# A change to a kernel

A Trainium2 kernel in raw Bass. Each change is traced through the code before it is run; then its result is given, and at the end why.

## The inputs

From the reference program:

~~~python
kernel_name = 'mk_early_fusion_embed_d1_tok_img1024_r4_794f15'
~~~

The reference program's inputs, by name, type and shape:

~~~text
x: float32 [16, 3, 96, 96]
x_txt: int32 [16, 32]
L0_tok_W: float32 [256, 768]
L0_tok_b: float32 [256]
L0_txt_weight_l: float32 [32000, 128]
L0_txt_weight_r: float32 [128, 256]
L0_attn_W_q: float32 [256, 1024]
L0_attn_W_k: float32 [256, 1024]
L0_attn_W_v: float32 [256, 1024]
L0_attn_W_gate: float32 [256, 1024]
L0_attn_b_gate: float32 [1024]
L0_attn_W_o: float32 [1024, 256]
L0_ffn_Wg: float32 [256, 8]
L0_ffn_W1: float32 [8, 256, 512]
L0_ffn_b1: float32 [8, 512]
L0_ffn_W2: float32 [8, 512, 256]
L0_ffn_b2: float32 [8, 256]
~~~

## The kernel

This version passes the check below. Parts that the changes do not touch are left out, as marked.

~~~python
from contextlib import ExitStack
import numpy as np
import concourse.bass as bass
from concourse import mybir
F32 = mybir.dt.float32
F32R = mybir.dt.float32r
I32 = mybir.dt.int32
U32 = mybir.dt.uint32
ALU = mybir.AluOpType
ACT = mybir.ActivationFunctionType
AX_X = mybir.AxisListType.X
P = 128
B, NP, NT = 16, 36, 32
T = NP + NT
TOK = B * T
D, PD = 256, 768
KE = 128
VOCAB = 32000
H, DK = 16, 64
HP = H // 2
E, FH = 8, 512
DC, PC, FC = D // P, PD // P, FH // P
HALF = TOK // 2
GB = 4
G = B // GB
GT = GB * T
# ... lines 27 to 35 left out
VT = -(-TOK // P)
VC = -(-VT // 2)
VTAIL = TOK - (VT - 1) * P
IT = HP // 2
def score_parts(g):
    end, at, parts = GT * (g + 1), 0, []
    for r, t0 in ((2 * g, GT * g), (2 * g + 1, P * (2 * g + 1)), (2 * g + 2, P * (2 * g + 2))):
# ... lines 43 to 49 left out
WF = DC * FH
EP = 3
RT = -(-TOK // P)
DUP = RT * P - TOK
PICKS = 2
# ... lines 55 to 62 stand in the diff
UNROLL = 2 * XG
assert (NB - 6) % UNROLL == 0
EARLY_W = 6
def build(nc, x_idx, patches, w_tok, b_tok, w_l, w_r, w_attn, w_v, w_o, w_gate, w_1, w_2, b_1, b_2, out, xrows, yrows):
    with ExitStack() as ctx:
        def sem(name):
            return ctx.enter_context(nc.semaphore(name))
        cursor = [16512]
        def sb(name, shape, dt=F32, at=None):
            c = cursor if at is None else at
            t = nc.alloc_sbuf_tensor_at(name, shape, dt, offset=c[0])
            c[0] += -(-int(np.prod(shape[1:])) * 4 // 32) * 32
            assert c[0] <= nc.sbuf_usable_end
            return t
        hT = sb("hT", [P, DC, TOK])
# ... lines 78 to 81 left out
        oT = sb("oT", [P, HP, TOK])
        wo = sb("wo", [P, HP, D])
# ... lines 84 to 86 left out
        ident = sb("ident", [P, P])
        mean_w = sb("mean_w", [P, P])
        ones = sb("ones", [P, 1])
        eps = sb("eps", [P, 1])
# ... lines 91 to 93 left out
        ok_col = sb("ok_col", [P, 1])
# ... lines 95 to 117 stand in the diff
        idx_u = sb("idx_u", [P, G], U32)
# ... lines 119 to 145 left out
        over = [start_w]
        w1 = sb("w1", [P, E, WF], at=over)
        w1lo = nc.alloc_sbuf_tensor_at("w1lo", [P, E, WF], F32R, offset=start_w)
        assert EARLY_W * WF * 4 <= start - start_w
        yin = nc.alloc_sbuf_tensor_at("yin", [P, PICKS, RT, D], F32, offset=start_w)
# ... lines 151 to 153 left out
        b2 = sb("b2", [P, E, D], at=over)
# ... lines 155 to 175 stand in the diff
        token = sb("token", [P, NB], at=over)
        spare = sb("spare", [P, NB], at=over)
        gather_u = sb("gather_u", [P, NB], U32, at=over)
        scatter_u = sb("scatter_u", [P, NB], U32, at=over)
        passed = sb("passed", [P, NB, E], at=over)
# ... lines 181 to 190 left out
        xc = sb("xc", [P, 2, DC, HALF])
        over = [start]
# ... lines 193 to 199 left out
        ps = ctx.enter_context(nc.psum_tensor("ps", [P, 8, 512], F32))
# ... lines 201 to 207 left out
        def squares(c):
            return oT[:, DC * c:DC * (c + 1), 0:HALF]
        def rstd(c):
# ... lines 211 to 226 stand in the diff
        s_const = sem("s_const")
        s_gt_mm, s_gt = sem("s_gt_mm"), sem("s_gt")
        s_patch_mm, s_text_mm, s_emb, s_txt = sem("s_patch_mm"), sem("s_text_mm"), sem("s_emb"), sem("s_txt")
        s_mean, s_xc, s_sq, s_var, s_std = sem("s_mean"), sem("s_xc"), sem("s_sq"), sem("s_var"), sem("s_std")
        s_rstd, s_xn, s_xnhi, s_xnlo = sem("s_rstd"), sem("s_xn"), sem("s_xnhi"), sem("s_xnlo")
        s_wload = [sem("s_wload0"), sem("s_wload1")]
        s_whi, s_wlo = sem("s_whi"), sem("s_wlo")
        s_proj, s_exp, s_u, s_scan, s_ku = sem("s_proj"), sem("s_exp"), sem("s_u"), sem("s_scan"), sem("s_ku")
        s_uok, s_qraw, s_a, s_qa = sem("s_uok"), sem("s_qraw"), sem("s_a"), sem("s_qa")
# ... lines 236 to 248 stand in the diff
        s_tx, s_xt, s_up, s_hb, s_th, s_hr, s_dn, s_yb = (
            sem(n) for n in ("s_tx", "s_xt", "s_up", "s_hb", "s_th", "s_hr", "s_dn", "s_yb"))
        s_gw, s_gset, s_gproj, s_gread, s_gterm, s_gbc, s_gdone = (
            sem(n) for n in ("s_gw", "s_gset", "s_gproj", "s_gread", "s_gterm", "s_gbc", "s_gdone"))
        s_link, s_link2, s_first, s_causal = sem("s_link"), sem("s_link2"), sem("s_first"), sem("s_causal")
        block = ctx.enter_context(nc.Block())
        def early(n, count):
            return isinstance(n, int) and n < count
# ... lines 257 to 267 left out
        def _(sp):
# ... lines 269 to 288 left out
            for hp in range(1, HP):
# ... lines 290 to 295 left out
                if hp <= EARLY_W:
                    sp.dma_start(w1[:, hp - 1], w_1[:, hp - 1]).then_inc(s_w1, 16)
            sp.wait_ge(s_ok, 1)
            in_range = sp.value_load(ok_sum[0:1, 0:1], min_val=0, max_val=P)
            with sp.If(in_range < P):
                with sp.Fori(0, HP) as hp:
                    sp.wait_ge(s_gdone, hp + 1)
                    sp.dma_start(gw[:], w_attn[bass.ds(hp, 1)].rearrange("o p n -> (o p) n")
# ... lines 304 to 321 stand in the diff
                for i in range(PICKS):
                    at = i * TOK + min(r0 * P, TOK - P)
                    sp.dma_start(yin[:, i, r0:r1],
# ... lines 325 to 342 left out
        def _(pe):
# ... lines 344 to 381 left out
            def keep_warm(n, bank):
                for _ in range(n):
                    pe.matmul(ps[:, bank, :], mean_w[:], first[:, 0:512], start=True, stop=True)
# ... lines 385 to 409 left out
            def value_tiles(j, bank):
                for q in range(2 if j < VC - 1 else 1):
                    r = 2 * j + q
                    w = P if r < VT - 1 else VTAIL
                    tok = slice(r * P, r * P + w)
# ... lines 415 to 420 left out
            def values(k, j):
                pe.wait_ge(s_wvlo, k + 1)
                pe.wait_ge(s_vev, VC * k + j)
                value_tiles(j, 6)
# ... lines 425 to 435 stand in the diff
                        k = slice(DK * h, DK * (h + 1))
                        last = pe.matmul(ps[:, bank + h, at:at + t1 - t0], kU[par][k, r * P:(r + 1) * P],
                                         qA[par][k, t0:t1], start=True, stop=True)
                last.then_inc(s_pmm, 1)
            def mix(a, par, g, bank=7):
                pe.wait_ge(s_p, 4 * a + g + 1)
                pe.wait_ge(s_vev, VC * (a // 2) + g + 2)
                if early(a, HP) and a == HP - 1 and g:
                    pe.wait_ge(s_o, 4 * a + g - 1)
                elif not (early(a, 1) and g == 0):
                    pe.wait_ge(s_o, 4 * a + g)
                new = GT * g
                for r, t0, t1, at in PARTS[g]:
                    for lo, hi in ((t0, min(new, t1)), (max(new, t0), t1)):
                        for h in range(2 if lo < hi else 0):
                            last = pe.matmul(ps[DK * h:DK * (h + 1), bank, lo - GT * g:hi - GT * g],
                                             vt[(a // 2) % 2][:, r, par * P + DK * h:par * P + DK * (h + 1)],
                                             pb[g % 2][:, h, at + lo - t0:at + hi - t0],
                                             start=r == 2 * g, stop=r == 2 * g + 2)
                    new = max(new, t1)
                last.then_inc(s_omm, 1)
# ... lines 457 to 499 left out
            pe.wait_ge(s_const, 6)
# ... lines 501 to 504 left out
            for hp in range(1, HP):
# ... lines 506 to 518 stand in the diff
                    pe.wait_ge(s_gdone, hp + 1)
# ... lines 520 to 535 left out
                        last.then_inc(s_gbc, 1)
# ... lines 537 to 616 stand in the diff
                pe.wait_ge(s_gx[buf], count)
                if not early(b, 2):
# ... lines 619 to 655 left out
            def block_step(b, par, buf=None, count=None):
                up(b + 1, 1 - par)
# ... lines 658 to 696 stand in the diff
            up(1, 1)
# ... lines 698 to 712 left out
        def _(act):
# ... lines 714 to 767 left out
            def evacuate_o(a, g, bank=7):
                act.wait_ge(s_omm, 4 * a + g + 1)
                act.activation(oT[:, a, g * GT:(g + 1) * GT], ps[:, bank, 0:GT], ACT.Copy
                               ).then_inc(s_o, 1)
# ... lines 772 to 816 left out
            for hp in range(1, HP):
                if hp == 1 or (hp % 2 == 0 and hp // 2 + 1 < IT):
                    split_values(hp // 2 + 1)
# ... lines 820 to 826 stand in the diff
                    act.wait_ge(s_gdone, hp + 1)
                    act.activation(bneg[0][:], gw[:, WA:WA + 1], ACT.Copy, scale=-1.0).then_inc(s_gset, 1)
# ... lines 829 to 833 left out
            act.wait_ge(s_ok, 1)
# ... lines 835 to 852 stand in the diff
                act.wait_ge(s_th, b + 1)
                if not early(b, 2):
                    act.wait_ge(s_dn, b - 1)
                for j in range(FC):
                    col = b1[:, bass.ds(e, 1), j:j + 1].rearrange("p o n -> p (o n)")
                    last = act.activation(hr[par][:, j * P:(j + 1) * P], ps[:, 3 + par, j * P:(j + 1) * P], ACT.Relu,
# ... lines 859 to 892 stand in the diff
            relu(1, 1)
# ... lines 894 to 899 left out
        def _(dve):
            links = [0]
            def link(ins):
                links[0] += 1
                ins.then_inc(s_link, 1)
                dve.wait_ge(s_link, links[0])
# ... lines 906 to 963 left out
            def mask(a, g, bank=4):
                dve.wait_ge(s_pmm, 4 * a + g + 1)
                if not (early(a, 1) and g < 2):
                    dve.wait_ge(s_omm, 4 * a + g - 1)
                keep = causal[:, PAT[g]:PAT[g] + PW[g]].bitcast(U32).unsqueeze(1).to_broadcast([P, 2, PW[g]])
                dve.tensor_tensor(pb[g % 2][:, :, 0:PW[g]].bitcast(U32), ps[:, bank:bank + 2, 0:PW[g]].bitcast(U32), keep,
                                  ALU.bitwise_and).then_inc(s_p, 1)
# ... lines 971 to 1001 left out
            for hp in range(1, HP):
                pair_step(hp, hp % 2)
# ... lines 1004 to 1012 stand in the diff
                dve.wait_ge(s_qa, 2 * HP)
                dve.tensor_tensor(gx[:], xnhi[:].bitcast(F32), xnlo[:].bitcast(F32), ALU.add)
# ... lines 1015 to 1048 left out
            in_range = dve.value_load(ok_sum[0:1, 0:1], min_val=0, max_val=P)
# ... lines 1050 to 1157 stand in the diff
                    dve.wait_ge(s_up, b - 1)
                dve.tensor_copy(xthi[par][:], ps[:, 7 * par, 0:D]).then_inc(s_xthi, 1)
# ... lines 1160 to 1182 left out
            dve.wait_ge(s_owner, 1)
# ... lines 1184 to 1187 left out
            copy_h(1, 1)
# ... lines 1189 to 1194 stand in the diff
            add_b2(NB - 1, 1)
            dve.wait_ge(s_share, 1)
# ... lines 1197 to 1207 stand in the diff
        def _(pool):
            pool.memset(ident[:], 0.0).then_inc(s_const, 1)
            pool.memset(mean_w[:], 1.0 / D).then_inc(s_const, 1)
            pool.memset(eps[:], LN_EPS).then_inc(s_const, 1)
            pool.memset(ones[:], 1.0).then_inc(s_const, 1)
            pool.wait_ge(s_const, 4)
# ... lines 1214 to 1264 left out
            for hp in range(1, HP):
                if hp % 2 == 0 and hp // 2 + 1 < IT:
                    split_values(hp // 2 + 1)
                pair_step(hp, hp % 2, tail=hp == HP - 1)
# ... lines 1269 to 1311 stand in the diff
                                        out_offset=bass.IndirectOffsetOnAxis(ap=scatter_u[:, b:b + 1], axis=0),
# ... lines 1313 to 1319 stand in the diff
            for b in range(NB):
                if b + XG + 2 < NB:
                    gather(b + XG + 2)
                scatter(b)
def kernel(x, x_txt, L0_tok_W, L0_tok_b, L0_txt_weight_l, L0_txt_weight_r, L0_attn_W_q, L0_attn_W_k, L0_attn_W_v,
# ... lines 1325 to 1330 left out
    def rows(w, n):
        w = a(w)
        return w.reshape(n, P, w.shape[-1]).transpose(1, 0, 2)
# ... lines 1334 to 1352 left out
    nc = bacc.Bacc("TRN2", target_bir_lowering=False, num_devices=1)
# ... lines 1354 to 1360 stand in the diff
    return got.reshape(B, T, D)
~~~

## The check

Each version is built for the chip and then run in the instruction-level simulator with its race detector on. The run must end, and the outputs must be finite and agree with the reference within bounds. A version can fail by a data race, a semaphore race, a deadlock, NaN or inf, wrong values, a read of memory that it has not written, or a refusal by the build. The simulator fills memory that was never written with NaN and refuses most reads of bytes that still belong to an earlier tile. The race detector takes semaphore waits and drains, with what follows from them, as order. Queue order serves between TensorE's matmuls and transposes, except in the row-tile case below; on another engine it does not order a compute instruction's write after an earlier compute instruction's read, whatever the distance. It also counts as data races, when nothing orders them, two engines on one PSUM bank and 32-partition quadrant, reads included; two matmuls from different row tiles of one tiling mode into one bank and quadrant; and two Pool instructions in which different Q7 cores both read or both write the same 16 partitions, the cores being counted from each operand's start partition. A wait on an engine's compute instruction covers its earlier compute instructions. Most reads of SBUF or PSUM bytes last written under another tensor's name are refused, padding included.

## Change 1, to the kernel above

~~~diff
--- before.py
+++ after.py
@@ -55,8 +55,7 @@
 A = PICKS * RT
 NB = (PICKS * TOK - E) // P + E
 BN = -(-TOK // P)
-XQ = -(-HALF // P)
-XTAIL = HALF - (XQ - 1) * P
+OPB = (0, 1, 2, 3, 5)
 XG = 3
 NY = 4
 COMB = ((0, 3), (3, 6), (6, 8), (8, 9))
@@ -95,23 +94,24 @@
         ok_sum = sb("ok_sum", [1, 1], I32)
         b1 = sb("b1", [P, E, FC])
         wg = sb("wg", [P, DC, E])
-        tri = sb("tri", [P, P])
-        expert_no = sb("expert_no", [P, PICKS, RT, E])
-        seg = sb("seg", [P, E, A])
+        tri = sb("tri", [P, P], F32R)
+        ones_m = sb("ones_m", [P, P], F32R)
+        expert_no = sb("expert_no", [P, RT, PICKS, E])
         steps = sb("steps", [P, E, BN])
         block_start = sb("block_start", [P, NB])
         block_no = sb("block_no", [P, NB, E])
         place = sb("place", [P, P])
-        row_no = sb("row_no", [P, PICKS, RT])
+        row_no = sb("row_no", [P, RT, PICKS])
         ones_e = sb("ones_e", [P, E])
         spare_no = sb("spare_no", [P, NB])
-        lgT = sb("lgT", [E, TOK])
-        lg = sb("lg", [P, RT, E])
+        top = sb("top", [P, RT, E])
+        topi = sb("topi", [P, RT, E], U32)
+        low = sb("low", [P, RT, E])
         pr = sb("pr", [P, RT, E])
-        top = sb("top", [P, RT, 8])
-        topi = sb("topi", [P, RT, 8], U32)
-        topf = sb("topf", [P, RT, 8])
-        rs = sb("rs", [P, 3, RT])
+        rs = sb("rs", [P, 2, RT])
+        share = sb("share", [P, RT, PICKS])
+        blocks = sb("blocks", [P, 1 + E])
+        before = sb("before", [P, E])
         idx_i = sb("idx_i", [P, G], I32)
         idx_f = sb("idx_f", [P, G])
         idx_n = sb("idx_n", [P, G])
@@ -155,21 +155,22 @@
         hrow = sb("hrow", [P, RT, D], at=over)
         cursor[0] = max(cursor[0], over[0])
         over = [at_xn]
-        xrow = sb("xrow", [P, 2, XQ, D], at=over)
+        xrow = sb("xrow", [P, RT, D], at=over)
+        xT = [sb(f"xT{i}", [P, D], at=over) for i in range(2)]
+        pick = sb("pick", [P, RT, PICKS, E], F32R, at=over)
+        spread = [sb(f"spread{i}", [P, 6], at=over) for i in range(2)]
+        moments = sb("moments", [P, RT, 2], at=over)
+        std = sb("std", [P, RT], at=over)
+        rstd_r = sb("rstd_r", [P, RT], at=over)
         assert over[0] <= start_o
         over = [start_o]
-        share = sb("share", [P, PICKS, RT], at=over)
-        pick = sb("pick", [P, PICKS, RT, E], at=over)
-        total = sb("total", [P, E, A], at=over)
-        upto = sb("upto", [P, E, A], at=over)
         more = sb("more", [P, E, BN], at=over)
-        blocks = sb("blocks", [P, 3, E], at=over)
         pos_e = sb("pos_e", [P, A, E], at=over)
         pos = sb("pos", [P, A], at=over)
         pos_i = sb("pos_i", [P, A], I32, at=over)
         place_of = sb("place_of", [P, A], at=over)
+        place_i = sb("place_i", [P, A], I32, at=over)
         border = sb("border", [P, A], at=over)
-        in_block = sb("in_block", [P, A, NB], at=over)
         at_place = sb("at_place", [P, A, P], F32R, at=over)
         entry = sb("entry", [P, A, NB], F32R, at=over)
         table = sb("table", [P, NB], at=over)
@@ -211,16 +212,10 @@
             return oT[:, 2 * DC + c, 0:HALF]
         def deviation_at(c):
             return oT[:, 2 * DC + 2 + c, 0:HALF]
-        def squares_of(g):
-            return oT[:, DC * (g % 2):DC * (g % 2 + 1), 0:GT]
-        def rstd_of(g):
-            return oT[:, 2 * DC + g % 2, 0:GT]
-        def centred(g):
-            return xc[:, g // 2, :, (g % 2) * GT:(g % 2 + 1) * GT]
-        def std_of(g):
-            return oT[:, 2 * DC + 2 + g % 2, 0:GT]
-        def group(t, g):
-            return t[:, :, g * GT:(g + 1) * GT]
+        def token0(r):
+            return min(r * P, TOK - P)
+        def last_group(r):
+            return (token0(r) + P - 1) // GT
         s_idx_in, s_idx, s_gath = sem("s_idx_in"), sem("s_idx"), sem("s_gath")
         s_emb_in = [sem(f"s_emb_in{i}") for i in range(EP + 1)]
         s_wr, s_wo, s_wg = sem("s_wr"), sem("s_wo"), sem("s_wg")
@@ -236,13 +231,14 @@
         s_vmm, s_vev, s_pmm, s_p, s_omm, s_o = (sem(n) for n in ("s_vmm", "s_vev", "s_pmm", "s_p", "s_omm", "s_o"))
         s_wv, s_wvhi, s_wvlo = sem("s_wv"), sem("s_wvhi"), sem("s_wvlo")
         s_okcol, s_okmm, s_ok, s_way = sem("s_okcol"), sem("s_okmm"), sem("s_ok"), sem("s_way")
-        s_womm, s_h2 = sem("s_womm"), sem("s_h2")
-        s_rows_mm, s_rows, s_xrows, s_out = sem("s_rows_mm"), sem("s_rows"), sem("s_xrows"), sem("s_out")
+        s_op, s_mom, s_std2, s_norm, s_hrow = (sem(n) for n in ("s_op", "s_mom", "s_std2", "s_norm", "s_hrow"))
+        s_turn, s_xT, s_lgmm, s_pick, s_count = (sem(n) for n in ("s_turn", "s_xT", "s_lgmm", "s_pick", "s_count"))
+        s_xrows, s_out = sem("s_xrows"), sem("s_out")
         s_yin, s_comb = [sem(f"s_yin{i}") for i in range(len(COMB))], sem("s_comb")
         s_scat = [sem(f"s_scat{i}") for i in range(NY)]
-        s_lgmm, s_lgt, s_lgtok, s_prob, s_exps = (sem(n) for n in ("s_lgmm", "s_lgt", "s_lgtok", "s_prob", "s_exps"))
-        s_pick, s_count, s_share, s_off, s_place, s_entry, s_tabmm, s_owner, s_tab = (
-            sem(n) for n in ("s_pick", "s_count", "s_share", "s_off", "s_place", "s_entry", "s_tabmm", "s_owner", "s_tab"))
+        s_prob, s_exps, s_share, s_place, s_tabmm, s_owner, s_tab = (
+            sem(n) for n in ("s_prob", "s_exps", "s_share", "s_place", "s_tabmm", "s_owner", "s_tab"))
+        s_w1late = sem("s_w1late")
         s_w1, s_w2, s_bias, s_w1hi, s_w1lo, s_xthi = (
             sem(n) for n in ("s_w1", "s_w2", "s_bias", "s_w1hi", "s_w1lo", "s_xthi"))
         s_gx = [sem(f"s_gx{i}") for i in range(XG)]
@@ -304,18 +300,16 @@
                                  ).then_inc(s_gw, 16)
             sp.wait_ge(s_way, 1)
             sp.wait_ge(s_o, 4 * HP)
-            sp.dma_start(w1[:, EARLY_W:], w_1[:, EARLY_W:]).then_inc(s_w1, 16)
+            sp.dma_start(w1[:, EARLY_W:], w_1[:, EARLY_W:]).then_inc(s_w1late, 16)
             sp.dma_start(w2[:], w_2).then_inc(s_w2, 16)
             sp.dma_start(b2[:], b_2.to_broadcast([P, E * D])).then_inc(s_bias, 16)
-            def rows(dram, t, c, done):
-                at = c * HALF
-                sp.dma_start(dram[at:at + (XQ - 1) * P].rearrange("(q p) d -> p q d", p=P), t[:, c, 0:XQ - 1]
-                             ).then_inc(done, 16)
-                sp.dma_start(dram[at + (XQ - 1) * P:at + HALF], t[0:XTAIL, c, XQ - 1]).then_inc(done, 16)
-            for c in range(2):
-                sp.wait_ge(s_rows, 3 + c)
-                rows(xrows, xrow, c, s_xrows)
-            sp.wait_ge(s_xrows, 64)
+            for r in range(RT):
+                sp.wait_ge(s_norm, r + 1)
+                p0 = DUP if r == RT - 1 else 0
+                for i in range(PICKS):
+                    at = i * TOK + token0(r)
+                    sp.dma_start(xrows[at + p0:at + P], xrow[p0:P, r]).then_inc(s_xrows, 16)
+            sp.wait_ge(s_xrows, 16 * PICKS * RT)
             for i in range(NY):
                 sp.wait_ge(s_scat[i], 16 * len(range(i, NB, NY)))
             for n, (r0, r1) in enumerate(COMB):
@@ -425,11 +419,7 @@
             def pair_scores(a, par, g, bank=4):
                 pe.wait_ge(s_qa, 2 * a + 1 + g // 2)
                 pe.wait_ge(s_ku, 2 * a + 2)
-                if early(a, HP) and a == HP - 1 and g:
-                    pe.wait_ge(s_p, 4 * a + g - 1)
-                    pe.wait_ge(s_o, 4 * a)
-                    pe.wait_ge(s_vev, VC * IT)
-                elif not (early(a, 1) and g == 0):
+                if not (early(a, 1) and g == 0):
                     pe.wait_ge(s_p, 4 * a + g)
                 for r, t0, t1, at in PARTS[g]:
                     for h in range(2):
@@ -506,13 +496,36 @@
                 pair_step(hp)
             mix(HP - 2, 0, G - 1)
             pe.wait_ge(s_okcol, 1)
+            pe.wait_ge(s_vev, VC * IT)
+            pe.matmul(ps[0:1, 6, 0:1], ok_col[:, 0:1], ones[:, 0:1], start=True, stop=True).then_inc(s_okmm, 1)
+            def out_part(r, a0, a1):
+                tok, bank = slice(token0(r), token0(r) + P), OPB[r % len(OPB)]
+                if a0 == 0:
+                    if r >= len(OPB):
+                        pe.wait_ge(s_hrow, r - len(OPB) + 1)
+                    for m in range(DC):
+                        pe.matmul(ps[:, bank, m * P:(m + 1) * P], hT[:, m, tok], ident[:], start=(m == 0), stop=False)
+                for a in range(a0, a1):
+                    last = pe.matmul(ps[:, bank, 0:D], oT[:, a, tok], wo[:, a, :], start=False, stop=(a == HP - 1))
+                if a1 == HP:
+                    last.then_inc(s_op, 1)
+            pe.wait_ge(s_wo, 16)
             pe.wait_ge(s_qraw, 2 * HP)
-            pe.matmul(ps[0:1, 0, 0:1], ok_col[:, 0:1], ones[:, 0:1], start=True, stop=True).then_inc(s_okmm, 1)
-            for g in range(G):
-                pair_scores(HP - 1, 1, g, bank=4 + 2 * (g % 2))
-                if g:
-                    mix(HP - 1, 1, g - 1, bank=3 - (g - 1) % 2)
-            mix(HP - 1, 1, G - 1, bank=3 - (G - 1) % 2)
+            pe.wait_ge(s_o, 4 * (HP - 2) + 2)
+            out_part(0, 0, HP - 1)
+            pair_scores(HP - 1, 1, 0)
+            out_part(1, 0, HP - 1)
+            mix(HP - 1, 1, 0, bank=6)
+            pair_scores(HP - 1, 1, 1)
+            out_part(2, 0, 4)
+            mix(HP - 1, 1, 1, bank=7)
+            pair_scores(HP - 1, 1, 2)
+            out_part(2, 4, HP - 1)
+            out_part(3, 0, 2)
+            mix(HP - 1, 1, 2, bank=6)
+            pair_scores(HP - 1, 1, 3)
+            out_part(3, 2, HP - 1)
+            mix(HP - 1, 1, 3, bank=7)
             def general():
                 with pe.Fori(0, HP) as hp:
                     pe.wait_ge(s_gw, 16 * hp + 16)
@@ -537,80 +550,90 @@
             pe.wait_ge(s_ok, 1)
             in_range = pe.value_load(ok_sum[0:1, 0:1], min_val=0, max_val=P)
             with pe.If(in_range < P):
+                for r in range(4):
+                    tok = slice(token0(r), token0(r) + P)
+                    pe.matmul(ps[:, OPB[r], 0:D], oT[:, 0, tok], wo[:, 0, :], start=False, stop=True)
                 general()
-            def out_projection(g, m):
-                if g >= 2:
-                    pe.wait_ge(s_h2, 2 * (g - 2) + m + 1)
-                if m == 0 and g == 1:
-                    pe.wait_ge(s_o, 4 * HP)
-                for a in range(HP):
-                    last = pe.matmul(ps[:, 2 * (g % 2) + m, 0:GT], wo[:, a, m * P:(m + 1) * P],
-                                     oT[:, a, g * GT:(g + 1) * GT], start=(a == 0), stop=(a == HP - 1))
-                last.then_inc(s_womm, 1)
-            def mean_of(g):
-                pe.wait_ge(s_h2, 2 * (g + 1))
-                if g >= 2:
-                    pe.wait_ge(s_std, 2 + g - 1)
+                pe.wait_ge(s_way, 1)
+                for r in range(4):
+                    out_part(r, 0, HP - 1)
+            def turn(r):
+                pe.wait_ge(s_norm, r + 1)
+                if r >= 1:
+                    pe.wait_ge(s_xT, r)
                 for m in range(DC):
-                    last = pe.matmul(ps[:, 4 + g % 2, 0:GT], mean_w[:], group(hT, g)[:, m, :],
-                                     start=(m == 0), stop=(m == DC - 1))
-                last.then_inc(s_mean, 1)
-            def variance_of(g):
-                pe.wait_ge(s_sq, 2 + g + 1)
+                    o = m * P
+                    last = pe.transpose(ps[:, 4, o:o + P], xrow[:, r, m * P:(m + 1) * P], ident[:])
+                last.then_inc(s_turn, 1)
+            def logits(r):
+                pe.wait_ge(s_xT, r + 1)
+                if r >= 1:
+                    pe.wait_ge(s_pick, r)
                 for m in range(DC):
-                    last = pe.matmul(ps[:, 4 + g % 2, 0:GT], mean_w[:], squares_of(g)[:, m, :],
-                                     start=(m == 0), stop=(m == DC - 1))
-                last.then_inc(s_var, 1)
-            def logits(g):
-                pe.wait_ge(s_xn, 2 + g + 1)
-                if g >= 2:
-                    pe.wait_ge(s_lgt, g - 1)
-                for m in range(DC):
-                    last = pe.matmul(ps[0:E, 6 + g % 2, 0:GT], wg[:, m, :], centred(g)[:, m, :],
+                    last = pe.matmul(ps[:, 6, r * E:(r + 1) * E], xT[r % 2][:, m * P:(m + 1) * P], wg[:, m, :],
                                      start=(m == 0), stop=(m == DC - 1))
                 last.then_inc(s_lgmm, 1)
-            pe.wait_ge(s_wo, 16)
+            def count(r):
+                pe.wait_ge(s_pick, r + 1)
+                def add(matrix, i, n, lo, start=False, stop=False):
+                    moved = pick[:, r, i:i + n] if lo <= 2 * r + i else pick[:, r, i:i + 1].to_broadcast([P, n, E])
+                    return pe.matmul(ps[:, 7, lo * E:(lo + n) * E], matrix[:], moved, start=start, stop=stop)
+                if r == 0:
+                    add(tri, 0, 1, 0, start=True)
+                add(ones_m, 0, A - 2 * r, 2 * r + 1)
+                add(ones_m, 1, A - 2 * r - 1, 2 * r + 2)
+                if r == 0:
+                    last = add(tri, 1, 1, 1)
+                else:
+                    last = add(tri, 0, 2, 2 * r, stop=(r == RT - 1))
+                last.then_inc(s_count, 1)
             pe.wait_ge(s_wg, 16)
-            pe.wait_ge(s_o, 4 * (HP - 1) + 1)
+            pe.wait_ge(s_const, 7)
+            pe.wait_ge(s_o, 4 * HP)
             pe.wait_ge(s_p, 4 * HP)
             pe.wait_ge(s_way, 1)
-            out_projection(0, 0)
-            out_projection(0, 1)
-            out_projection(1, 0)
-            mean_of(0)
-            out_projection(1, 1)
-            variance_of(0)
-            out_projection(2, 0)
-            mean_of(1)
-            out_projection(2, 1)
-            variance_of(1)
-            out_projection(3, 0)
-            mean_of(2)
+            half_a = HP // 2
+            for r in range(4):
+                out_part(r, HP - 1, HP)
+            out_part(4, 0, half_a)
+            turn(0)
+            out_part(4, half_a, HP)
+            turn(1)
+            out_part(5, 0, half_a)
             logits(0)
-            out_projection(3, 1)
-            variance_of(2)
-            mean_of(3)
+            turn(2)
+            out_part(5, half_a, HP)
             logits(1)
-            def turn_rows(c, banks3):
-                for q in range(XQ):
-                    w = P if q < XQ - 1 else XTAIL
-                    for m in range(DC):
-                        o = (q % 2) * D + m * P
-                        last = pe.transpose(ps[0:w, banks3[q // 2], o:o + P], xc[:, c, m, q * P:q * P + w], ident[:])
-                last.then_inc(s_rows_mm, 1)
-            def turn_stream(r0, r1):
-                for r in range(r0, r1):
-                    t0 = min(r * P, TOK - P)
-                    for m in range(DC):
-                        o = ((r - r0) % 2) * D + m * P
-                        last = pe.transpose(ps[:, (r - r0) // 2, o:o + P], hT[:, m, t0:t0 + P], ident[:])
-                last.then_inc(s_rows_mm, 1)
-            def turn_logits():
-                pe.wait_ge(s_lgt, G)
-                for r in range(RT):
-                    t0 = min(r * P, TOK - P)
-                    last = pe.transpose(ps[:, 4, r * E:(r + 1) * E], lgT[:, t0:t0 + P], ident[0:E, 0:E])
-                last.then_inc(s_lgtok, 1)
+            turn(3)
+            out_part(6, 0, half_a)
+            logits(2)
+            count(0)
+            out_part(6, half_a, HP)
+            logits(3)
+            count(1)
+            turn(4)
+            out_part(7, 0, half_a)
+            count(2)
+            out_part(7, half_a, HP)
+            count(3)
+            logits(4)
+            turn(5)
+            out_part(8, 0, half_a)
+            count(4)
+            out_part(8, half_a, HP)
+            logits(5)
+            turn(6)
+            count(5)
+            turn(7)
+            logits(6)
+            pe.wait_ge(s_hrow, 6)
+            keep_warm(1, 0)
+            turn(8)
+            count(6)
+            logits(7)
+            logits(8)
+            count(7)
+            count(8)
             def turn_x(b, par, buf=None, count=None):
                 if isinstance(b, int):
                     buf, count = b % XG, 16 * (b // XG + 1)
@@ -658,39 +681,16 @@
                 turn_x(b + 2, par, buf, count)
                 turn_h(b, par)
                 down(b - 1, 1 - par)
-            pe.wait_ge(s_h2, 2 * G)
-            turn_stream(0, 5)
-            variance_of(3)
-            logits(2)
-            logits(3)
-            pe.wait_ge(s_std, 2 + G - 1)
-            turn_logits()
-            pe.wait_ge(s_rows, 1)
-            turn_stream(5, RT)
-            pe.wait_ge(s_lgt, G)
-            turn_rows(0, (6, 7, 3))
-            pe.wait_ge(s_rows, 2)
-            turn_rows(1, (0, 1, 2))
-            pe.wait_ge(s_const, 7)
-            pe.wait_ge(s_pick, 1)
-            picks = pick[:].rearrange("p i r e -> p (i r e)")
-            pe.wait_ge(s_prob, 1)
-            pe.matmul(ps[:, 4, 0:A * E], tri[:], picks, start=True, stop=True)
-            pe.wait_ge(s_std, 2 + G)
-            pe.matmul(ps[:, 5, 0:A * E], mean_w[:], picks, start=True, stop=True).then_inc(s_count, 1)
-            pe.wait_ge(s_rows, 3)
-            keep_warm(7, 3)
+            keep_warm(3, 0)
             for a in range(A):
-                if a % RT == 0:
-                    pe.wait_ge(s_place, a // RT + 1)
-                    pe.wait_ge(s_entry, a // RT + 1)
+                pe.wait_ge(s_place, a + 1)
                 last = pe.matmul(ps[:, 6, 0:NB], at_place[:, a, :], entry[:, a], start=(a == 0), stop=(a == A - 1))
             last.then_inc(s_tabmm, 1)
-            keep_warm(5, 3)
+            keep_warm(5, 0)
             pe.wait_ge(s_owner, 1)
             pe.wait_ge(s_w1lo, E)
             pe.wait_ge(s_w2, 16)
-            pe.wait_ge(s_rows, 4)
+            pe.wait_ge(s_hrow, RT)
             turn_x(0, 0)
             turn_x(1, 1)
             up(0, 0)
@@ -820,7 +820,7 @@
                 pair_step(hp)
             evacuate_o(HP - 2, G - 1)
             for g in range(G):
-                evacuate_o(HP - 1, g, bank=3 - g % 2)
+                evacuate_o(HP - 1, g, bank=6 + g % 2)
             def general():
                 with act.Fori(0, HP) as hp:
                     act.wait_ge(s_gw, 16 * hp + 16)
@@ -835,18 +835,6 @@
             in_range = act.value_load(ok_sum[0:1, 0:1], min_val=0, max_val=P)
             with act.If(in_range < P):
                 general()
-            def rows(n, c, banks3, tail):
-                act.wait_ge(s_rows_mm, n + 1)
-                act.activation(xrow[:, c, 0:4].rearrange("p (a q) d -> p a (q d)", a=2),
-                               ps[:, banks3:banks3 + 2, :], ACT.Copy)
-                act.activation(xrow[0:XTAIL, c, 4], ps[0:XTAIL, tail, 0:D], ACT.Copy).then_inc(s_rows, 1)
-            def stream_rows(n, r0, r1):
-                act.wait_ge(s_rows_mm, n + 1)
-                last = act.activation(hrow[:, r0:r0 + 4].rearrange("p (a q) d -> p a (q d)", a=2),
-                                      ps[:, 0:2, :], ACT.Copy)
-                if r1 > r0 + 4:
-                    last = act.activation(hrow[:, r0 + 4], ps[:, 2, 0:D], ACT.Copy)
-                last.then_inc(s_rows, 1)
             def relu(b, par):
                 at = owner_i[0:1, b:b + 1] if isinstance(b, int) else owner_i[0:1, bass.ds(b, 1)]
                 e = act.value_load(at, min_val=0, max_val=E - 1)
@@ -859,34 +847,42 @@
                                           bias=col)
                 last.then_inc(s_hr, 1)
             load_table(ACT.Sqrt)
-            def square_of(g):
-                act.wait_ge(s_xc, 2 + g + 1)
-                act.activation(squares_of(g), centred(g), ACT.Square).then_inc(s_sq, 1)
-            def deviation_of(g):
-                act.wait_ge(s_var, 2 + g + 1)
-                act.activation(std_of(g), ps[:, 4 + g % 2, 0:GT], ACT.Sqrt, bias=eps[:]).then_inc(s_std, 1)
-            def copy_logits(g):
-                act.wait_ge(s_lgmm, g + 1)
-                act.activation(lgT[:, g * GT:(g + 1) * GT], ps[0:E, 6 + g % 2, 0:GT], ACT.Copy).then_inc(s_lgt, 1)
-            square_of(0)
-            deviation_of(0)
-            square_of(1)
-            deviation_of(1)
-            square_of(2)
-            copy_logits(0)
-            deviation_of(2)
-            square_of(3)
-            copy_logits(1)
-            stream_rows(0, 0, 5)
+            def deviation_of(r):
+                act.wait_ge(s_mom, r + 1)
+                act.activation(std[:, r:r + 1], moments[:, r, 1:2], ACT.Sqrt, bias=eps[:]).then_inc(s_std2, 1)
+            def keep_row(r):
+                act.wait_ge(s_op, r + 1)
+                act.activation(hrow[:, r], ps[:, OPB[r % len(OPB)], 0:D], ACT.Copy).then_inc(s_hrow, 1)
+            def keep_turned(r):
+                act.wait_ge(s_turn, r + 1)
+                if r >= 2:
+                    act.wait_ge(s_lgmm, r - 1)
+                act.activation(xT[r % 2][:], ps[:, 4, 0:D], ACT.Copy).then_inc(s_xT, 1)
+            keep_row(0)
+            for r in range(1, 4):
+                keep_row(r)
+                deviation_of(r - 1)
             deviation_of(3)
+            keep_turned(0)
+            keep_row(4)
+            keep_turned(1)
+            deviation_of(4)
+            keep_turned(2)
+            keep_row(5)
+            keep_turned(3)
+            deviation_of(5)
+            for r in (6, 7):
+                keep_row(r)
+                deviation_of(r)
+                keep_turned(r - 2)
+            keep_row(8)
+            keep_turned(6)
+            deviation_of(8)
+            keep_turned(7)
+            keep_turned(8)
             load_table(ACT.Exp)
-            copy_logits(2)
-            copy_logits(3)
             act.wait_ge(s_prob, 1)
-            act.activation(pr[:], lg[:], ACT.Exp).then_inc(s_exps, 1)
-            stream_rows(1, 5, RT)
-            rows(2, 0, 6, 3)
-            rows(3, 1, 0, 2)
+            act.activation(pr[:], low[:], ACT.Exp).then_inc(s_exps, 1)
             act.wait_ge(s_owner, 1)
             act.wait_ge(s_bias, 32)
             relu(0, 0)
@@ -1004,9 +1000,9 @@
             dve.wait_ge(s_uok, HP + 1)
             dve.tensor_reduce(ok_col[:], u_ok[:], AX_X, ALU.min).then_inc(s_okcol, 1)
             dve.wait_ge(s_okmm, 1)
-            dve.tensor_copy(ok_sum[:], ps[0:1, 0, 0:1]).then_inc(s_ok, 1)
+            dve.tensor_copy(ok_sum[:], ps[0:1, 6, 0:1]).then_inc(s_ok, 1)
             for g in range(G):
-                mask(HP - 1, g, bank=4 + 2 * (g % 2))
+                mask(HP - 1, g)
             dve.wait_ge(s_ok, 1)
             def general():
                 dve.wait_ge(s_o, 4 * HP)
@@ -1050,108 +1046,89 @@
             with dve.If(in_range < P):
                 general()
             dve.drain().then_inc(s_way, 1)
-            def residual(g, m):
-                dve.wait_ge(s_womm, 2 * g + m + 1)
-                dve.tensor_tensor(group(hT, g)[:, m, :], group(hT, g)[:, m, :], ps[:, 2 * (g % 2) + m, 0:GT], ALU.add
-                                  ).then_inc(s_h2, 1)
-            def centre_of(g):
-                dve.wait_ge(s_mean, 2 + g + 1)
-                dve.wait_ge(s_h2, 2 * (g + 1))
-                dve.tensor_tensor(centred(g), group(hT, g),
-                                  ps[:, 4 + g % 2, 0:GT].unsqueeze(1).to_broadcast([P, DC, GT]), ALU.subtract
-                                  ).then_inc(s_xc, 1)
-            def normalise_of(g):
-                dve.wait_ge(s_std, 2 + g + 1)
-                dve.reciprocal(rstd_of(g), std_of(g)).then_inc(s_rstd, 1)
-                dve.wait_ge(s_rstd, 2 + g + 1)
-                dve.wait_ge(s_sq, 2 + g + 1)
-                dve.tensor_tensor(centred(g), centred(g), rstd_of(g).unsqueeze(1).to_broadcast([P, DC, GT]), ALU.mult
-                                  ).then_inc(s_xn, 1)
-            residual(0, 0)
-            residual(0, 1)
-            residual(1, 0)
-            centre_of(0)
-            residual(1, 1)
+            def take_moments(r):
+                dve.wait_ge(s_hrow, r + 1)
+                link(dve.bn_stats(spread[r % 2][:], hrow[:, r]))
+                dve.bn_aggr(moments[:, r], spread[r % 2][:]).then_inc(s_mom, 1)
+            def normalise_of(r):
+                dve.wait_ge(s_std2, r + 1)
+                link(dve.reciprocal(rstd_r[:, r:r + 1], std[:, r:r + 1]))
+                dve.wait_ge(s_mom, r + 1)
+                dve.tensor_scalar(xrow[:, r], hrow[:, r], moments[:, r, 0:1], rstd_r[:, r:r + 1], ALU.subtract, ALU.mult).then_inc(s_norm, 1)
+            def choose(r):
+                dve.wait_ge(s_lgmm, r + 1)
+                logits = ps[:, 6, r * E:(r + 1) * E]
+                link(dve.max(top[:, r, :], logits))
+                link(dve.max_index(topi[:, r, :], top[:, r, :], logits))
+                dve.tensor_tensor(pick[:, r], expert_no[:, r],
+                                  topi[:, r, 0:PICKS].unsqueeze(2).to_broadcast([P, PICKS, E]), ALU.is_equal
+                                  ).then_inc(s_pick, 1)
+            dve.wait_ge(s_const, 7)
+            take_moments(0)
+            take_moments(1)
             normalise_of(0)
-            residual(2, 0)
-            centre_of(1)
-            residual(2, 1)
+            take_moments(2)
             normalise_of(1)
-            residual(3, 0)
-            centre_of(2)
-            residual(3, 1)
-            centre_of(3)
+            take_moments(3)
             normalise_of(2)
             normalise_of(3)
-            def wide(t):
-                return t.unsqueeze(2).to_broadcast([P, RT, E])
-            logits = ps[:, 4, 0:RT * E].rearrange("p (r e) -> p r e", e=E)
-            dve.wait_ge(s_const, 7)
-            dve.wait_ge(s_lgtok, 1)
-            link(dve.tensor_reduce(rs[:, 0, :], logits, AX_X, ALU.max))
-            dve.tensor_tensor(lg[:], logits, wide(rs[:, 0, :]), ALU.subtract).then_inc(s_prob, 1)
-            dve.wait_ge(s_exps, 1)
-            link(dve.tensor_reduce(rs[:, 1, :], pr[:], AX_X, ALU.add))
-            link(dve.reciprocal(rs[:, 1, :], rs[:, 1, :]))
-            link(dve.tensor_tensor(pr[:], pr[:], wide(rs[:, 1, :]), ALU.mult))
-            for r in range(RT):
-                last = dve.max(top[:, r, :], pr[:, r, :])
-            link(last)
-            for r in range(RT):
-                last = dve.max_index(topi[:, r, :], top[:, r, :], pr[:, r, :])
-            link(last)
-            link(dve.tensor_copy(topf[:], topi[:]))
-            def by_pick(t):
-                return t[:, :, 0:PICKS].rearrange("p r i -> p i r")
-            dve.tensor_tensor(pick[:], expert_no[:],
-                              by_pick(topf).unsqueeze(3).to_broadcast([P, PICKS, RT, E]), ALU.is_equal
-                              ).then_inc(s_pick, 1)
-            link(dve.tensor_tensor(rs[:, 2, :], top[:, :, 0], top[:, :, 1], ALU.add))
-            link(dve.reciprocal(rs[:, 2, :], rs[:, 2, :]))
-            link(dve.tensor_tensor(share[:], by_pick(top),
-                                   rs[:, 2, :].unsqueeze(1).to_broadcast([P, PICKS, RT]), ALU.mult))
-            dve.memset(share[0:DUP, :, RT - 1], 0.0).then_inc(s_share, 1)
-            flat = "p e a -> p (e a)"
-            dve.wait_ge(s_count, 1)
-            link(dve.tensor_scalar(total[:], ps[:, 5, 0:A * E].rearrange("p (a e) -> p e a", e=E), float(D), None,
+            take_moments(4)
+            normalise_of(4)
+            choose(0)
+            take_moments(5)
+            choose(1)
+            normalise_of(5)
+            choose(2)
+            take_moments(6)
+            choose(3)
+            normalise_of(6)
+            for r in (7, 8):
+                take_moments(r)
+                choose(r - 3)
+                normalise_of(r)
+            for r in range(6, RT):
+                choose(r)
+            rank = ps[:, 7, 0:A * E].rearrange("p (a e) -> p a e", e=E)
+            total = ps[:, 7, A * E:(A + 1) * E].unsqueeze(2).to_broadcast([P, E, BN])
+            dve.wait_ge(s_count, RT)
+            link(dve.tensor_tensor(more[:], total, steps[:], ALU.is_gt))
+            link(dve.tensor_reduce(blocks[:, 1:1 + E], more[:], AX_X, ALU.add))
+            link(dve.tensor_tensor_scan(before[:], ones_e[:], blocks[:, 0:E], 0.0, ALU.mult, ALU.add))
+            link(dve.scalar_tensor_tensor(pos_e[:], before[:].unsqueeze(1).to_broadcast([P, A, E]), float(P), rank,
+                                          ALU.mult, ALU.add))
+            dve.wait_ge(s_pick, RT)
+            link(dve.tensor_tensor(pos_e[:], pos_e[:], pick[:].bitcast(F32).rearrange("p r i e -> p (r i) e"),
                                    ALU.mult))
-            link(dve.tensor_tensor_scan(upto[:].rearrange(flat), seg[:].rearrange(flat), total[:].rearrange(flat),
-                                        0.0, ALU.mult, ALU.add))
-            link(dve.tensor_tensor(more[:], upto[:, :, A - 1:A].to_broadcast([P, E, BN]), steps[:], ALU.is_gt))
-            link(dve.tensor_reduce(blocks[:, 0, :], more[:], AX_X, ALU.add))
-            link(dve.tensor_tensor_scan(blocks[:, 1, :], ones_e[:], blocks[:, 0, :], 0.0, ALU.mult, ALU.add))
-            link(dve.tensor_tensor(blocks[:, 1, :], blocks[:, 1, :], blocks[:, 0, :], ALU.subtract))
-            link(dve.tensor_tensor(upto[:], upto[:], total[:], ALU.subtract))
-            link(dve.scalar_tensor_tensor(upto[:], blocks[:, 1, :].unsqueeze(2).to_broadcast([P, E, A]), float(P),
-                                          upto[:], ALU.mult, ALU.add))
-            link(dve.tensor_tensor(pos_e[:], ps[:, 4, 0:A * E].rearrange("p (a e) -> p a e", e=E),
-                                   upto[:].rearrange("p e a -> p a e"), ALU.add))
-            dve.wait_ge(s_pick, 1)
-            link(dve.tensor_tensor(pos_e[:], pos_e[:], pick[:].rearrange("p i r e -> p (i r) e"), ALU.mult))
             link(dve.tensor_reduce(pos[:], pos_e[:], AX_X, ALU.add))
             link(dve.tensor_copy(pos_i[:], pos[:]))
-            link(dve.tensor_scalar(pos_i[:], pos_i[:], P - 1, None, ALU.bitwise_and))
-            link(dve.tensor_copy(place_of[:], pos_i[:]))
+            link(dve.tensor_scalar(place_i[:], pos_i[:], P - 1, None, ALU.bitwise_and))
+            link(dve.tensor_copy(place_of[:], place_i[:]))
             link(dve.tensor_tensor(border[:], pos[:], place_of[:], ALU.subtract))
-            dve.tensor_tensor(in_block[:], block_start[:].unsqueeze(1).to_broadcast([P, A, NB]),
-                              border[:].unsqueeze(2).to_broadcast([P, A, NB]), ALU.is_equal).then_inc(s_off, 1)
-            for i in range(PICKS):
-                a = slice(i * RT, (i + 1) * RT)
-                dve.tensor_tensor(at_place[:, a], place[:].unsqueeze(1).to_broadcast([P, RT, P]),
-                                  place_of[:, a].unsqueeze(2).to_broadcast([P, RT, P]), ALU.is_equal
+            for a in range(A):
+                dve.tensor_scalar(entry[:, a, :], block_start[:], border[:, a:a + 1],
+                                  row_no[:, a // PICKS, a % PICKS:a % PICKS + 1], ALU.is_equal, ALU.mult)
+                dve.tensor_scalar(at_place[:, a, :], place[:], place_of[:, a:a + 1], None, ALU.is_equal
                                   ).then_inc(s_place, 1)
-            link(dve.tensor_tensor(passed[:], blocks[:, 1, :].unsqueeze(1).to_broadcast([P, NB, E]), block_no[:],
-                                   ALU.is_le))
+            link(dve.tensor_tensor(passed[:], before[:].unsqueeze(1).to_broadcast([P, NB, E]), block_no[:], ALU.is_le))
             link(dve.tensor_reduce(owner[:], passed[:], AX_X, ALU.add))
             dve.tensor_scalar(owner_i[:], owner[:], -1.0, None, ALU.add).then_inc(s_owner, 1)
             dve.wait_ge(s_tabmm, 1)
+            dve.tensor_scalar(gather_u[:], ps[:, 6, 0:NB], -1.0, 0.0, ALU.add, ALU.max).then_inc(s_tab, 1)
             link(dve.tensor_copy(table[:], ps[:, 6, 0:NB]))
-            link(dve.tensor_scalar(token[:], table[:], TOK + 0.5, -float(TOK), ALU.is_gt, ALU.mult))
-            link(dve.tensor_tensor(token[:], token[:], table[:], ALU.add))
-            dve.tensor_scalar(gather_u[:], token[:], -1.0, 0.0, ALU.add, ALU.max).then_inc(s_tab, 1)
             link(dve.tensor_scalar(spare[:], table[:], 0.5, 1.0, ALU.is_lt, ALU.mult))
             link(dve.scalar_tensor_tensor(spare[:], spare_no[:], 1.0, spare[:], ALU.add, ALU.mult))
             dve.scalar_tensor_tensor(scatter_u[:], table[:], -1.0, spare[:], ALU.add, ALU.add).then_inc(s_tab, 1)
+            dve.tensor_tensor(low[:], top[:], top[:, :, 0:1].to_broadcast([P, RT, E]), ALU.subtract).then_inc(s_prob, 1)
+            def weigh():
+                dve.wait_ge(s_exps, 1)
+                link(dve.tensor_reduce(rs[:, 0, :], pr[:], AX_X, ALU.add))
+                link(dve.reciprocal(rs[:, 0, :], rs[:, 0, :]))
+                link(dve.tensor_tensor(pr[:], pr[:], rs[:, 0, :].unsqueeze(2).to_broadcast([P, RT, E]), ALU.mult))
+                link(dve.tensor_tensor(rs[:, 1, :], pr[:, :, 0], pr[:, :, 1], ALU.add))
+                link(dve.reciprocal(rs[:, 1, :], rs[:, 1, :]))
+                link(dve.tensor_tensor(share[:], pr[:, :, 0:PICKS],
+                                       rs[:, 1, :].unsqueeze(2).to_broadcast([P, RT, PICKS]), ALU.mult))
+                dve.memset(share[0:DUP, RT - 1, :], 0.0).then_inc(s_share, 1)
             def copy_x(b, par):
                 dve.wait_ge(s_tx, b + 1)
                 if not early(b, 2):
@@ -1189,6 +1166,8 @@
             copy_x(2, 0)
             for b in range(1, NB - 2):
                 block_step(b, b % 2)
+                if b == 2:
+                    weigh()
             copy_h(NB - 1, 1)
             add_b2(NB - 3, 1)
             add_b2(NB - 2, 0)
@@ -1197,11 +1176,11 @@
             for n, (r0, r1) in enumerate(COMB):
                 dve.wait_ge(s_yin[n], 16 * PICKS)
                 for r in range(r0, r1):
-                    last = dve.scalar_tensor_tensor(yin[:, 0, r], yin[:, 0, r], share[:, 0, r:r + 1], hrow[:, r],
+                    last = dve.scalar_tensor_tensor(yin[:, 0, r], yin[:, 0, r], share[:, r, 0:1], hrow[:, r],
                                                     ALU.mult, ALU.add)
                 link(last)
                 for r in range(r0, r1):
-                    last = dve.scalar_tensor_tensor(yin[:, 1, r], yin[:, 1, r], share[:, 1, r:r + 1], yin[:, 0, r],
+                    last = dve.scalar_tensor_tensor(yin[:, 1, r], yin[:, 1, r], share[:, r, 1:2], yin[:, 0, r],
                                                     ALU.mult, ALU.add)
                 last.then_inc(s_comb, 1)
         @block.gpsimd
@@ -1269,43 +1248,39 @@
             def iota(t, pattern, base, step=0):
                 return pool.iota(t, pattern=pattern, base=base, channel_multiplier=step,
                                  allow_small_or_imprecise_dtypes=True)
-            iota(expert_no[:], [[0, PICKS], [0, RT], [1, E]], 0)
+            iota(expert_no[:], [[0, RT], [0, PICKS], [1, E]], 0)
             iota(steps[:], [[0, E], [P, BN]], 0)
             iota(block_start[:], [[P, NB]], 0)
             iota(block_no[:], [[1, NB], [0, E]], 0)
             iota(place[:], [[1, P]], 0)
-            iota(row_no[:, :, 0:RT - 1], [[TOK, PICKS], [P, RT - 1]], 1, 1)
-            iota(row_no[:, :, RT - 1:RT], [[TOK, PICKS], [0, 1]], TOK - P + 1, 1)
+            iota(row_no[:, 0:RT - 1], [[P, RT - 1], [TOK, PICKS]], 1, 1)
+            iota(row_no[:, RT - 1], [[TOK, PICKS]], TOK - P + 1, 1)
             iota(spare_no[:], [[P, NB]], PICKS * TOK, 1)
             pool.memset(ones_e[:], 1.0)
-            pool.memset(seg[:], 1.0)
-            pool.memset(tri[:], 1.0).then_inc(s_link2, 1)
+            pool.memset(blocks[:, 0:1], 0.0)
+            pool.memset(ones_m[:].bitcast(F32), 1.0)
+            pool.memset(tri[:].bitcast(F32), 1.0).then_inc(s_link2, 1)
             pool.wait_ge(s_link2, 2)
-            pool.memset(seg[:, :, 0:1], 0.0)
             pool.memset(steps[:, :, 0:1], -1.0)
-            pool.memset(row_no[0:DUP, :, RT - 1:RT], 0.0)
-            pool.memset(expert_no[0:DUP, :, RT - 1, :], -1.0)
+            pool.memset(row_no[0:DUP, RT - 1], 0.0)
+            pool.memset(expert_no[0:DUP, RT - 1], -1.0)
             pool.affine_select(out=tri[:], in_=tri[:], compare_op=ALU.is_gt, fill=0.0, base=0,
                                pattern=[[1, P]], channel_multiplier=-1).then_inc(s_const, 1)
             pool.wait_ge(s_way, 1)
             pool.wait_ge(s_o, 4 * HP)
-            pool.wait_ge(s_w1, 16 * EARLY_W + 16)
+            pool.wait_ge(s_w1, 16 * EARLY_W)
             for e in range(E):
+                if e == EARLY_W:
+                    pool.wait_ge(s_w1late, 16)
                 pool.tensor_copy(w1hi[:, e], w1[:, e]).then_inc(s_w1hi, 1)
                 pool.wait_ge(s_w1hi, e + 1)
                 pool.tensor_tensor(w1lo[:, e], w1[:, e], w1hi[:, e].bitcast(F32), ALU.subtract).then_inc(s_w1lo, 1)
-            pool.wait_ge(s_off, 1)
-            pool.wait_ge(s_const, 7)
-            for i in range(PICKS):
-                a = slice(i * RT, (i + 1) * RT)
-                pool.tensor_tensor(entry[:, a, :], in_block[:, a],
-                                   row_no[:, i].unsqueeze(2).to_broadcast([P, RT, NB]), ALU.mult).then_inc(s_entry, 1)
             def gather(b):
                 if b >= XG:
                     pool.wait_ge(s_tx, b - XG + 1)
                 pool.indirect_dma_start(out=xg[b % XG][:], out_offset=None, in_=xrows,
                                         in_offset=bass.IndirectOffsetOnAxis(ap=gather_u[:, b:b + 1], axis=0),
-                                        bounds_check=TOK - 1).then_inc(s_gx[b % XG], 16)
+                                        bounds_check=PICKS * TOK - 1).then_inc(s_gx[b % XG], 16)
             def scatter(b):
                 pool.wait_ge(s_yb, b + 1)
                 pool.indirect_dma_start(out=yrows,
@@ -1313,7 +1288,7 @@
                                         in_=yb[b % NY][:], in_offset=None, bounds_check=PICKS * TOK + NB * P - 1
                                         ).then_inc(s_scat[b % NY], 16)
             pool.wait_ge(s_tab, 1)
-            pool.wait_ge(s_xrows, 64)
+            pool.wait_ge(s_xrows, 16 * PICKS * RT)
             for b in range(XG + 2):
                 gather(b)
             pool.wait_ge(s_tab, 2)
@@ -1354,7 +1329,7 @@
     ins = {n: nc.dram_tensor(n, v.shape, mybir.dt.from_np(v.dtype), kind="ExternalInput").ap()
            for n, v in arrays.items()}
     out = nc.dram_tensor("out", (TOK, D), F32, kind="ExternalOutput").ap()
-    xrows = nc.dram_tensor("xrows", (TOK, D), F32, kind="Internal").ap()
+    xrows = nc.dram_tensor("xrows", (PICKS * TOK, D), F32, kind="Internal").ap()
     yrows = nc.dram_tensor("yrows", (PICKS * TOK + NB * P, D), F32, kind="Internal").ap()
     build(nc, **ins, out=out, xrows=xrows, yrows=yrows)
     got = run(nc, [arrays], core_ids=[0]).results[0]["out"]
~~~

### Trace

1. The diff, hunk by hunk.
- Constants: XQ and XTAIL go, and `OPB = (0, 1, 2, 3, 5)` comes.
- Tiles: `tri` becomes F32R. `ones_m`, `low`, `blocks`, `before`, `share` are kept tiles. `seg`, `lgT`, `lg`, `topf`, `in_block` go. `xT`, `pick`, `spread`, `moments`, `std`, `rstd_r` follow `xrow` at `at_xn`.
- SP: `s_w1late`, and two copies of each row into `xrows`.
- PE: `out_part` in token-major form, `turn`, `logits`, `count` in banks 0-7.
- ACT: `keep_row`, `deviation_of`, `keep_turned`.
- DVE: `take_moments`, `normalise_of`, `choose`, a new ranking, `weigh`.
- Pool: iotas, the w1 split, wider gather bounds.

2. Sizes. TOK=1088, RT=9, DUP=64, A=18, NB=24, GT=272. Kept tiles lose `seg` 576, `lgT` 4352, `lg` and `topf` 288 each, and gain `ones_m` 512 plus small ones, so they shrink. The `at_xn` list is 9216+2048+576+64+96+64+64 = 12128 bytes against 10240. `assert over[0] <= start_o` guards it; `start_o` is in omitted lines.

3. Last pair. Is bank 6 free for `ps[0:1, 6, 0:1]`? `mix(HP - 2, 0, G - 1)` already waits s_vev >= 5*3+5 = 20 = VC*IT, so the new wait adds no hang. `mix(7, g=0)` overwrites bank 6 after s_p >= 29, which is the first mask after the DVE `ok_sum` copy. Closed.

4. Mix banks are 6,7,6,7. The g=1 mix waits s_o >= 28, so (6,3) in bank 7 is out. The g=2 mix waits 29 and g=3 waits 30, so banks 6 and 7 are emptied. The evacuation uses `6 + g % 2`. Scores return to banks 4 and 5, and `pe.wait_ge(s_p, 4 * a + g)` covers the previous mask. The removed s_o and s_vev waits belonged to scores in banks 6 and 7.

5. Does an early `out_part` read oT before it is written? Rows 0-3 cover tokens 0-511, groups 0 and 1. Pair 6, group 1 makes s_o 26, which is `4 * (HP - 2) + 2`. Pair 7 is added after s_o 32. Banks 0-3 were projection banks, presumably; s_qraw 16 precedes, and s_ku 16 too from row 1 on. The other readers are in omitted lines.

6. Written bits in `out_part`: the m=0 matmul has start and clears the bank, m=1 finds clear bits and overwrites, and the oT terms add. That agrees with the Trainium skill's PSUM page, where first_mm clears a whole bank's bits and a later matmul overwrites where clear. Row 4 uses bank 5 after s_p 32; rows 5-8 reuse banks 0-3 after s_hrow 1-4.

7. Bank sharing between engines. Bank 4: `turn(r)` waits s_xT r. Bank 6: `logits(r)` waits s_pick r, after `max` and `max_index` were linked. Bank 7: DVE reads only after s_count 9. `keep_warm(1, 0)` waits s_hrow 6, and row 5 is the last reader of bank 0. `xT[r % 2]` is rewritten after s_lgmm r-1, when logits(r-2) is done. No collision.

8. Is there a cycle among PE, ACT and DVE? Start: ACT keep_row(1), deviation(0) needs s_mom 1; DVE has take_moments(0), then take_moments(1), then normalise 0; `turn(0)` follows. ACT keep_turned(0) precedes keep_row(4), and PE runs turn(0) before finishing row 4. Middle: ACT deviation(5) needs s_mom 6, so DVE needs choose(0), fed by logits(0), which PE issues before row 5 is finished. Then choose(2) needs logits(2), which needs s_pick 2 and s_xT 3, all earlier. End: count(5) needs choose(5), behind take_moments(8), which needs keep_row(8) after keep_turned(5); PE finished row 8 and turn(5) before. normalise_of(8) needs deviation(8), after keep_turned(6), whose turn(6) needs s_norm 7; PE issues turn(6) before count(5). turn(8) needs keep_turned(7), then logits(7), logits(8) follow. No cycle.

9. DVE write after read: `spread[r % 2]` is rewritten by take_moments(r) after bn_aggr(r-2) read it. Before take 2 stands normalise 0 with `s_mom, r + 1`; before take 5 stands normalise 3; before take 8 stands normalise 6. Each is a wait on the needed bn_aggr. `rstd_r`, `top`, `topi` are linked before use.

10. Ranking arithmetic. For r=0: tri fills column 0 with start, ones spread pick 0 over columns 1..18 and pick 1 over 2..18, then tri adds pick 1 to column 1. For r=8: ones send pick 0 to 17,18 and pick 1 to 18, and tri adds to 16,17. Column 18 is the total, up to 152 columns, in one bank. tri keeps i>p, a strict prefix. `blocks[:, 0:E]` with a zero first gives the exclusive prefix, and Pool's memset of it is before s_const 7, on which DVE waits. Duplicate partitions 0-63 of row 8 have expert -1 and row_no 0, so they add nothing.

11. New operands. `scalar_tensor_tensor` and `more` each have one PSUM input. `entry` takes two F32 pointer scalars. topi U32 against F32 is converted on load. `ones_m` is memset through an F32 bitcast and read as F32R by TensorE: is that refused? The value 1.0 is exact and the tensor is the same; the Trainium skill does not say whether the builder wants a rounding producer. This remains open.

12. Tail. Row numbers are 1..2176, and gather uses value-1 up to 2175 = `PICKS * TOK - 1`. SP writes 18 copies, 288 increments, waited for in full; row 8 writes from p0=64, so no overlap. After s_tab 1 DVE still reads bank 6 for `table`. Can PE overwrite it? turn_x uses banks 0 and 7; `up` needs s_xt from DVE `copy_x`, which follows the `table` copy. Closed.

13. w1 split: s_w1 reaches 96 from six copies, and experts 6 and 7 wait s_w1late 16. `low` goes to ACT before relu(0), and `weigh` waits s_exps after block 2, so it cannot hang. share is complete before `s_share`. Softmax over eight sorted logits equals the full softmax.

14. No fault was found. The riskiest accesses are bank 6, closed by `logits` waiting on s_pick, and the F32R `ones_m`, with the overlay bound unseen. The forecast is a pass, with a build refusal as the main alternative.

Verdict before the run: it passes the check (chance of passing: 72 in 100).

### Result

The version passed the check. It also gave the right result on a Trainium2 chip.

## Why change 1 passed

A near version failed with a data race:

~~~text
PsumBankConflict: PSUM bank conflict (core 0): DVE READ(ps) and the earlier Activation READ(ps) both use PSUM bank 0, partitions 0-31, and nothing orders them: the earlier instruction is Activation instruction #135 and engine DVE is only synchronized with Activation instructions through #134.
Prior Instruction I-3694 : ACT Activation wait:S[s_op]>=1 out=[dt.float32@hrow_124_set:[[2304, 128], [1, 256]]] in=[dt.float32@ps_set:[[4096, 128], [1, 256]], 0, 1, 0] func=ActivationFunctionType.Copy  update:S[s_hrow]++1
[cut]
~~~

From that version to this one (the hunks that bear on the fault; one other is left out):

~~~diff
--- before.py
+++ after.py
@@ -860,21 +859,26 @@
                     act.wait_ge(s_lgmm, r - 1)
                 act.activation(xT[r % 2][:], ps[:, 4, 0:D], ACT.Copy).then_inc(s_xT, 1)
-            for r in range(4):
-                deviation_of(r)
+            keep_row(0)
+            for r in range(1, 4):
                 keep_row(r)
+                deviation_of(r - 1)
+            deviation_of(3)
             keep_turned(0)
+            keep_row(4)
             keep_turned(1)
             deviation_of(4)
-            keep_row(4)
             keep_turned(2)
+            keep_row(5)
             keep_turned(3)
-            for r in range(5, RT):
+            deviation_of(5)
+            for r in (6, 7):
+                keep_row(r)
                 deviation_of(r)
-                if r < RT - 1:
-                    keep_turned(r - 1)
-                    keep_row(r)
-            for r in range(RT - 2, RT):
-                keep_turned(r)
-            keep_row(RT - 1)
+                keep_turned(r - 2)
+            keep_row(8)
+            keep_turned(6)
+            deviation_of(8)
+            keep_turned(7)
+            keep_turned(8)
             load_table(ACT.Exp)
             act.wait_ge(s_prob, 1)
@@ -1044,6 +1048,6 @@
             dve.drain().then_inc(s_way, 1)
             def take_moments(r):
-                dve.wait_ge(s_op, r + 1)
-                link(dve.bn_stats(spread[r % 2][:], ps[:, OPB[r % len(OPB)], 0:D]))
+                dve.wait_ge(s_hrow, r + 1)
+                link(dve.bn_stats(spread[r % 2][:], hrow[:, r]))
                 dve.bn_aggr(moments[:, r], spread[r % 2][:]).then_inc(s_mom, 1)
             def normalise_of(r):
@@ -1051,6 +1055,5 @@
                 link(dve.reciprocal(rstd_r[:, r:r + 1], std[:, r:r + 1]))
                 dve.wait_ge(s_mom, r + 1)
-                dve.tensor_scalar(xrow[:, r], ps[:, OPB[r % len(OPB)], 0:D], moments[:, r, 0:1], rstd_r[:, r:r + 1],
-                                  ALU.subtract, ALU.mult).then_inc(s_norm, 1)
+                dve.tensor_scalar(xrow[:, r], hrow[:, r], moments[:, r, 0:1], rstd_r[:, r:r + 1], ALU.subtract, ALU.mult).then_inc(s_norm, 1)
             def choose(r):
                 dve.wait_ge(s_lgmm, r + 1)
~~~

The easiest place to break was the reading of each `out_part` result out of PSUM. Two engines want that row: ACT, to keep it in `hrow`, and DVE, for its moments and normalisation. In this version only ACT reads the bank, in `keep_row`. DVE starts `take_moments(r)` with `dve.wait_ge(s_hrow, r + 1)` and reads `hrow[:, r]`, as `normalise_of` does. Reuse of the bank by row r, five rows later, then needs only `pe.wait_ge(s_hrow, r - len(OPB) + 1)`.

The near version shows what reading `hrow` prevents. There `take_moments` waited on `s_op, r + 1`, the same semaphore as `keep_row`, and ran `bn_stats` on `ps[:, OPB[r % len(OPB)], 0:D]`; `normalise_of` read that bank too. The message names an ACT Copy that waits `S[s_op]>=1` and writes `hrow`, so row 0 in bank 0, against a DVE read that is synchronized only through the instruction before it. The DVE instruction is not named: `normalise_of(0)` is likely, since its `s_std2` wait covers the deviation issued just before that copy. `bn_stats` of a row was already ordered before that row's copy: ACT ran `deviation_of(r)`, which waits on `s_mom`, ahead of `keep_row(r)`.

The deciding rule is stated by the check and by the Trainium skill's PSUM page: two engines on one bank and quadrant collide, reads against reads included.

The trace in hindsight. The forecast was right. Steps 6 and 7 decide it, but thinly: step 6 gives the PE reuse wait on s_hrow, and step 7 concludes "No collision" from banks 4, 6, 7 and the warm-up in bank 0, without quoting `dve.wait_ge(s_hrow, r + 1)` or saying that DVE reads `hrow` where ACT alone reads banks 0, 1, 2, 3, 5. That is the place where the near version failed.

Step 5's "s_ku 16 too from row 1 on" holds: `pair_scores(HP - 1, 1, 0)`, issued before `out_part(1, 0, HP - 1)`, waits `2 * a + 2` = 16. 

The result settles step 11's doubt about the F32R memsets and step 2's unseen `start_o` bound. Steps 2 and 5 rested on left-out lines.

To carry over. When a change makes two engines consume one matmul result, check that only one of them reads the PSUM bank, or that a completion wait separates their reads; a shared wait on the matmul does not order the readers.
